# Graph attention layer followed by a top-two mixture-of-experts feed-forward block

A Trainium2 kernel in raw Bass, and a series of changes to it. Each change is traced through the code, then its result is given.

The kernel runs an attention layer over graph edges, then routes each of the 6400 padded tokens to two of eight experts and adds the weighted expert results to the residual. Each engine has its own block of instructions, and named semaphores order them; every DMA adds 16 to its semaphore. In the routing loop DVE computes a row for each pick, 6400 rows being set aside for each expert, and Pool scatters `x3` into `xsd` by those rows. SP then loads `xsd` tile by tile in 256-row tiles, and the expert results pass through `yst` into `ysd`, where the tiles are packed end to end. After `experts_done` Pool gathers two `ysd` rows per token into `cy`, and DVE weighs them and adds them to `cx`.

## The inputs

The reference program's inputs, by name, type and shape:

~~~text
x: float32 [6250, 256]
src: int32 [200000]
dst: int32 [200000]
L0_gnn_Wk: float32 [256, 256]
L0_gnn_bk: float32 [256]
L0_gnn_Wq: float32 [256, 256]
L0_gnn_bq: float32 [256]
L0_gnn_Wv: float32 [256, 256]
L0_gnn_bv: float32 [256]
L0_gnn_Wa: float32 [256, 256]
L0_gnn_ba: float32 [256]
L0_gnn_rel_att: float32 [8, 32, 32]
L0_gnn_rel_msg: float32 [8, 32, 32]
L0_gnn_rel_pri: float32 [8]
L0_gnn_skip: float32 []
L0_mix_kln_weight: float32 [8, 1, 32]
L0_mix_kln_bias: float32 [8, 1, 32]
L0_mix_vln_weight: float32 [8, 1, 32]
L0_mix_vln_bias: float32 [8, 1, 32]
L0_ffn_Wg: float32 [256, 8]
L0_ffn_bg: float32 [8]
L0_ffn_W1: float32 [8, 256, 1024]
L0_ffn_b1: float32 [8, 1024]
L0_ffn_W2: float32 [8, 1024, 256]
L0_ffn_b2: float32 [8, 256]
~~~

## The kernel

This version passes the check below. Parts that the changes do not touch are left out, as marked.

~~~python
from contextlib import ExitStack
import concourse.bass as bass
from concourse import mybir
F32 = mybir.dt.float32
I32 = mybir.dt.int32
U32 = mybir.dt.uint32
ALU = mybir.AluOpType
ACT = mybir.ActivationFunctionType
X = mybir.AxisListType.X
P = 128
N = 6250
E = 200000
D = 256
H = 8
DK = D // H
HALVES = D // P
NT = 50
RT = -(-N // P)
NP = NT * P
SLOTS = 8
GROUPS = 8
FAST = SLOTS * GROUPS
UNROLL = 3
BLOCKS = 13
EROWS = BLOCKS * P
SCHED = 512
SKIP = 65536.0
PASSES = -(-RT * GROUPS // UNROLL)
NEG = -1.0e30
LN_EPS = 1e-5
NE = 8
HID = 1024
HC = HID // P
TOK = 2 * P
NB = 5
CAP = NP
LEAST = -(-2 * NP // TOK)
MOST = LEAST + NE
TABLE = 64
PJ = 9
ATT = 30
SPL = 12
RTL = 18
def bcast(ap, dims):
    return ap.to_broadcast(dims)
def build(nc, a, out):
    kvd = nc.dram_tensor("kv_table", (NP, 2 * D), F32, kind="Internal").ap()
    xntd = nc.dram_tensor("xn_transposed", (NT, P, D), F32, kind="Internal").ap()
    aggd = nc.dram_tensor("aggregated", (NT, P, D), F32, kind="Internal").ap()
    rpd = nc.dram_tensor("row_pointers", ((NT + 1) * P, 1), I32, kind="Internal").ap()
    x2d = nc.dram_tensor("residual", (NP, D), F32, kind="Internal").ap()
    xsd = nc.dram_tensor("routed_rows", (NE * CAP + TOK, D), F32, kind="Internal").ap()
    ysd = nc.dram_tensor("expert_rows", (MOST * TOK, D), F32, kind="Internal").ap()
    schedd = nc.dram_tensor("schedule", (SCHED, 1), I32, kind="Internal").ap()
    with ExitStack() as root:
        root.enter_context(nc.allow_non_contiguous_dma(reason="columns of a few thousand entries, once"))
        def sb(ctx, name, shape, dt=F32):
            return ctx.enter_context(nc.sbuf_tensor(name, shape, dt))
        def pb(ctx, name, shape, dt=F32):
            return ctx.enter_context(nc.psum_tensor(name, shape, dt))
        def sem(name):
            return root.enter_context(nc.semaphore(name))
        ident = sb(root, "ident", [P, P])
        ones = sb(root, "ones", [P, P])
        a_fold = sb(root, "a_fold", [P, HALVES, D])
        mix_w = sb(root, "mix_w", [P, HALVES, P])
        aba = sb(root, "aba", [P, D])
        small = sb(root, "small", [P, 16])
        alpha = small[:, 0:1]
        two_minus_alpha = small[:, 1:2]
        eps_ln = small[:, 2:3]
# ... lines 72 to 187 left out
        b1r = sb(root, "b1r", [NE * HC, P])
        b2b = sb(root, "b2b", [P, NE, D])
        bgb = sb(root, "bgb", [P, NE])
        iota_i = sb(root, "iota_i", [P, NE], I32)
        iotae = sb(root, "iotae", [P, NE])
        region = sb(root, "region", [P, NE])
        below = sb(root, "below", [P, P])
        zrows = sb(root, "zrows", [P, 2, D])
        route_w = sb(root, "route_w", [P, NT, 2])
        rows_y = sb(root, "rows_y", [P, NT * 2])
        route_r = sb(root, "route_r", [P, NT, 2], I32)
        base = sb(root, "base", [P, NE])
        route_f = sb(root, "route_f", [P, 2, NT * 2])
        tf = sb(root, "tf", [P, 5, NE])
        ti = sb(root, "ti", [P, 4, NE], I32)
        fpos_ei = sb(root, "fpos_ei", [1, TABLE], I32)
        frow = sb(root, "frow", [1, 3, TABLE])
        trow = sb(root, "trow", [1, TABLE], I32)
        cidx = [sb(root, f"cidx{b}", [P, 2], I32) for b in range(2)]
        cy = [sb(root, f"cy{b}", [P, 2, D]) for b in range(2)]
        cx = [sb(root, f"cx{b}", [P, D]) for b in range(2)]
        rt = ExitStack()
        fx = sb(rt, "fx", [P, NB, D])
        fxnt = sb(rt, "fxnt", [P, NB, HALVES, P])
        fagg = sb(rt, "fagg", [P, NB, D])
        faggt = sb(rt, "faggt", [P, NB, HALVES, P])
        x2 = sb(rt, "x2", [P, NB, D])
        x3 = sb(rt, "x3", [P, NB, D])
        x3t = sb(rt, "x3t", [P, NB, HALVES, P])
        fst = sb(rt, "fst", [P, NB, 6])
        fmv = sb(rt, "fmv", [P, NB, 2])
        frs = sb(rt, "frs", [P, NB, 1])
        lg = sb(rt, "lg", [P, NB, NE])
        top = sb(rt, "top", [P, NB, 8])
        topi = sb(rt, "topi", [P, NB, 8], U32)
        topf = sb(rt, "topf", [P, NB, 8])
        gw = sb(rt, "gw", [P, NB, 4])
        pick = sb(rt, "pick", [P, 2, NB, NE])
        both = sb(rt, "both", [P, NB, NE])
# ... lines 227 to 229 left out
        rowi = sb(rt, "rowi", [P, 2, NB], I32)
        rt_ps = ExitStack()
        ps_r = pb(rt_ps, "ps_r", [P, NB + 1, D])
        ps_t2 = pb(rt_ps, "ps_t2", [P, NB + 1, D])
        ps_b = pb(rt_ps, "ps_b", [P, 512])
        rt_ps.close()
        rt.close()
        xp = ExitStack()
        xs = sb(xp, "xs", [P, 2, D])
        xst = sb(xp, "xst", [P, HALVES, TOK])
        hid = sb(xp, "hid", [P, HC, TOK])
        yst = sb(xp, "yst", [P, 2, D])
        xp_ps = ExitStack()
        ps_h = pb(xp_ps, "ps_h", [P, 4, 2, TOK])
        ps_y = pb(xp_ps, "ps_y", [P, 2, 512])
        ps_x = pb(xp_ps, "ps_x", [P, 2, D])
        xp_ps.close()
        xp.close()
        names = """pool_const w_in small_in first_in dve_pre dve_prj dve_att dve_pjl dve_attl dve_spt dve_spl dve_rtl dve_cbl
            c_free0 c_free1 cx_in0 cx_in1 cy_in0 cy_in1 cr0 cr1 out0 out1 dve_step act_pre pe_pre block_ready rows_in
            start_ready start_out end_in window_in sched_ready sched_out sched_in prep_done tables_ready pool_step
            pool_ready xnt_ready kvst_ready st_free xnt_out kv_out x2_free x_in0 x_in1 x_free var_ready std_ready xn_ready
            xt_ps hss_ready hstd_ready nh_ready proj_ps gram_ps mix_ready va_ready vb_ready half_summed summed o_idx
            o_winin o_kvidx o_gath o_sready o_pready o_vready o_sum att_done agg_out agg_ready left w_ffn w_ffns fx_in
            in_free agt_ps agt_sb res_ps var2 std2 x3_ready x3_ps x3_sb gate_ps gate_d gate_e both_ready rank_ps
            rows_ready scattered x2_ready x2_out route_done scat_free tab_ready zero_out xs_in xs_free xs_ps xs_sb h_ps
            h_sb y_ps y_used y_ready y_out y_free experts_done cidx_ready b1_ps b1_sb ffn_const""".split()
        S = {n: sem(n) for n in names}
        idx_ready = [sem(f"idx_ready{k}") for k in range(UNROLL)]
        gathered = [sem(f"gathered{k}") for k in range(UNROLL)]
        s_ready = [sem(f"s_ready{k}") for k in range(UNROLL)]
        p_ready = [sem(f"p_ready{k}") for k in range(UNROLL)]
        def chain(eng, s, i=0, per=0, first=0):
            n = [0]
            def link(ins, carry=False):
                n[0] += 1
                ins.then_inc(s, 1)
                eng.wait_ge(s, i * per + first + n[0])
                if carry:
                    eng.sem_inc(S["dve_step"], 1)
            link.n = n
            return link
        src_rows = a["src"]
        dst_rows = a["dst"]
        block = root.enter_context(nc.Block())
        def gather(pool, dst_ap, table, idx_ap, bound, s):
            pool.indirect_dma_start(out=dst_ap, out_offset=None, in_=table,
                                    in_offset=bass.IndirectOffsetOnAxis(ap=idx_ap, axis=0),
                                    bounds_check=bound, oob_is_err=False).then_inc(s, 16)
        def pool_wait(pool, s, value):
            pool.wait_ge(s, value)
            pool.sem_inc(S["pool_step"], 1)
        @block.sync
        def _(sp):
            sp.dma_start(first[:, :], dst_rows.rearrange("(j q) c -> q j c", q=P)[:, :, 0]).then_inc(S["first_in"], 16)
            for n, w in enumerate(("Wq", "Wk", "Wv", "Wa")):
                sp.dma_start(w_raw[:, n], a["L0_gnn_" + w].rearrange("(c p) n -> p c n", p=P)).then_inc(S["w_in"], 16)
            for n, b in enumerate(("bq", "bk", "bv")):
                sp.dma_start(b_col[:, n], a["L0_gnn_" + b].rearrange("(c p) -> p c", p=P)).then_inc(S["small_in"], 16)
            sp.dma_start(aba[:, :], a["L0_gnn_ba"].partition_broadcast(P)).then_inc(S["small_in"], 16)
            sp.wait_ge(S["pool_const"], 5)
            for n, r in enumerate(("rel_att", "rel_msg")):
                for h in range(H):
                    o = DK * (h % 4)
                    sp.dma_start(rel[o:o + DK, n, h // 4, o:o + DK], a["L0_gnn_" + r][h]).then_inc(S["small_in"], 16)
            for h in range(H):
                o = DK * (h % 4)
                sp.dma_start(pri[o:o + DK, h // 4:h // 4 + 1],
                             a["L0_gnn_rel_pri"][h:h + 1].partition_broadcast(DK)).then_inc(S["small_in"], 16)
            sp.dma_start(alpha, a["L0_gnn_skip"].partition_broadcast(P)).then_inc(S["small_in"], 16)
            for t, nme in ((kln_wc, "kln_weight"), (kln_bc, "kln_bias")):
                sp.dma_start(t[:, :], a["L0_mix_" + nme].rearrange("(c p) -> p c", p=P)).then_inc(S["small_in"], 16)
            for t, nme in ((vln_wb, "vln_weight"), (vln_bb, "vln_bias")):
                sp.dma_start(t[:, :], a["L0_mix_" + nme].partition_broadcast(P)).then_inc(S["small_in"], 16)
            sp.wait_ge(S["start_ready"], 1)
            sp.dma_start(rpd.rearrange("(t p) o -> p (t o)", p=P), start_i[:, :]).then_inc(S["start_out"], 16)
            sp.wait_ge(S["start_out"], 16)
            sp.dma_start(end_i[:, :], rpd[1:NP + 1, :].rearrange("(t p) o -> p (t o)", p=P)).then_inc(S["end_in"], 16)
            sp.wait_ge(S["sched_ready"], 1)
            sp.dma_start(schedd.rearrange("(c p) w -> p c w", p=P), sch_i[:, :, :]).then_inc(S["sched_out"], 16)
            sp.wait_ge(S["sched_out"], 16)
            sp.dma_start(sched[:, :], schedd.rearrange("(a f) w -> a (f w)", a=1)).then_inc(S["sched_in"], 16)
            sp.wait_ge(S["prep_done"], 1)
            with sp.Fori(0, NT // 2) as i:
                sp.wait_ge(S["x_free"], i + 1)
                for b in range(2):
                    sp.dma_start(xt[:, b, :], a["x"][bass.ds((2 * i + b) * P, P), :]).then_inc(S[f"x_in{b}"], 16)
            sp.wait_ge(S["att_done"], 1)
            sp.dma_start(aggd.rearrange("t p f -> p t f"), acc[:, :, :]).then_inc(S["agg_out"], 16)
            sp.wait_ge(S["agg_out"], 16)
            sp.wait_ge(S["left"], 3)
            sp.sem_inc(S["agg_ready"], 1)
            sp.dma_start(wg[:, :, :], a["L0_ffn_Wg"].rearrange("(c p) n -> p c n", p=P)).then_inc(S["w_ffns"], 16)
            sp.dma_start(b1r[:, :], a["L0_ffn_b1"].rearrange("e (c p) -> (e c) p", p=P)).then_inc(S["w_ffns"], 16)
            sp.dma_start(bgb[:, :], a["L0_ffn_bg"].partition_broadcast(P)).then_inc(S["w_ffns"], 16)
            sp.dma_start(b2b[:, :, :], a["L0_ffn_b2"].partition_broadcast(P)).then_inc(S["w_ffns"], 16)
            def load(i):
                sp.dma_start(fagg[:, :, :], aggd[bass.ds(NB * i, NB)].rearrange("t p f -> p t f")).then_inc(S["fx_in"], 16)
                sp.dma_start(fxnt[:, :, :, :], xntd[bass.ds(NB * i, NB)].rearrange("t p (c f) -> p t c f", c=HALVES))\
                    .then_inc(S["fx_in"], 16)
                sp.dma_start(fx[:, :, :], a["x"][bass.ds(NB * P * i, NB * P), :].rearrange("(t p) f -> p t f", p=P))\
                    .then_inc(S["fx_in"], 16)
            def store(i):
                sp.wait_ge(S["x2_ready"], i + 1)
                sp.dma_start(x2d[bass.ds(NB * P * i, NB * P), :].rearrange("(t p) f -> p t f", p=P), x2[:, :, :])\
                    .then_inc(S["x2_out"], 16)
                sp.wait_ge(S["x2_out"], 16 * i + 16)
                sp.sem_inc(S["x2_free"], 1)
            sp.sem_inc(S["x2_free"], 1)
            load(0)
            for e in range(NE):
                sp.dma_start(w1[:, e], a["L0_ffn_W1"][e].rearrange("(c p) n -> p c n", p=P)).then_inc(S["w_ffn"], 16)
                sp.dma_start(w2[:, e], a["L0_ffn_W2"][e].rearrange("(c p) n -> p c n", p=P)).then_inc(S["w_ffn"], 16)
            with sp.Fori(0, NT // NB - 1) as i:
                sp.wait_ge(S["in_free"], i + 1)
                load(i + 1)
                store(i)
            store(NT // NB - 1)
            sp.wait_ge(S["tab_ready"], 1)
            for e in range(NE):
                row = sp.value_load(ti[0:1, 2, e:e + 1], min_val=0, max_val=NE * CAP)
                sp.dma_start(xsd[bass.ds(row, TOK), :].rearrange("(b p) f -> p b f", p=P), zrows[:, :, :])\
                    .then_inc(S["zero_out"], 16)
            for t in range(LEAST, MOST):
                sp.dma_start(ysd[t * TOK:(t + 1) * TOK, :].rearrange("(b p) f -> p b f", p=P), zrows[:, :, :])\
                    .then_inc(S["zero_out"], 16)
            sp.wait_ge(S["zero_out"], 16 * (NE + MOST - LEAST))
            sp.wait_ge(S["route_done"], 3)
            def tile_row(f):
                return sp.value_load(trow[0:1, bass.ds(f, 1)], min_val=0, max_val=NE * CAP - TOK)
            def load_rows(f):
                sp.wait_ge(S["xs_free"], f + 1)
                sp.dma_start(xs[:, :, :], xsd[bass.ds(tile_row(f), TOK), :].rearrange("(b p) f -> p b f", p=P))\
                    .then_inc(S["xs_in"], 16)
            tiles = sp.value_load(ti[0:1, 3, 0:1], min_val=NE, max_val=MOST)
            sp.sem_inc(S["y_free"], 1)
            load_rows(0)
            with sp.Fori(0, tiles) as f:
                load_rows(f + 1)
                sp.wait_ge(S["y_ready"], f + 1)
                sp.dma_start(ysd[bass.ds(f * TOK, TOK), :].rearrange("(b p) f -> p b f", p=P), yst[:, :, :])\
                    .then_inc(S["y_out"], 16)
                sp.wait_ge(S["y_out"], 16 * f + 16)
                sp.sem_inc(S["y_free"], 1)
            sp.sem_inc(S["experts_done"], 1)
            with sp.Fori(0, NT // 2) as i:
                for b in range(2):
                    sp.wait_ge(S[f"c_free{b}"], i + 1)
                    sp.dma_start(cx[b][:, :], x2d[bass.ds((2 * i + b) * P, P), :]).then_inc(S[f"cx_in{b}"], 16)
            sp.wait_ge(S["out0"], 16 * (NT // 2))
            sp.wait_ge(S["out1"], 16 * (NT // 2))
        @block.gpsimd
        def _(pool):
            g = nc.gpsimd
            g.memset(ident[:, :], 0.0).then_inc(S["pool_const"], 1)
            g.memset(ones[:, :], 1.0).then_inc(S["pool_const"], 1)
            g.memset(rel[:, :, :, :], 0.0).then_inc(S["pool_const"], 1)
            g.iota(node_i[:, :], [[P, NT]], base=0, channel_multiplier=1).then_inc(S["pool_const"], 1)
            g.iota(slot_i[:, :], [[1, FAST]], base=0, channel_multiplier=0).then_inc(S["pool_const"], 1)
            g.iota(fpos_i[:, :], [[P, SCHED // P]], base=0, channel_multiplier=1).then_inc(S["pool_const"], 1)
            g.iota(k3_i[:, :], [[UNROLL, SCHED]], base=0, channel_multiplier=0).then_inc(S["pool_const"], 1)
            g.memset(upto[:, :], 1.0).then_inc(S["pool_const"], 1)
            g.memset(head_mask[:, :], 1.0).then_inc(S["pool_const"], 1)
            g.memset(start_i[:, NT:NT + 1], E).then_inc(S["pool_const"], 1)
            pool.wait_ge(S["pool_const"], 10)
            g.affine_select(out=ident[:, :], in_=ident[:, :], compare_op=ALU.not_equal, fill=1.0, base=0,
                            pattern=[[-1, P]], channel_multiplier=1).then_inc(S["pool_const"], 1)
            g.affine_select(out=upto[:, :], in_=upto[:, :], compare_op=ALU.is_ge, fill=0.0, base=0,
                            pattern=[[1, NT]], channel_multiplier=-1).then_inc(S["pool_const"], 1)
            hm = head_mask[:, :].rearrange("p (h d) -> p h d", h=4)
            g.affine_select(out=hm, in_=hm, compare_op=ALU.is_ge, fill=0.0, base=0,
                            pattern=[[-DK, 4], [0, DK]], channel_multiplier=1).then_inc(S["pool_const"], 1)
            pool.wait_ge(S["pool_const"], 13)
            g.affine_select(out=hm, in_=hm, compare_op=ALU.is_ge, fill=0.0, base=DK - 1,
# ... lines 404 to 424 left out
            for s in range(SLOTS):
                g.memset(iota8[:, s:s + 1], float(s)).then_inc(S["pool_ready"], 1)
            pool.wait_ge(S["pool_ready"], UNROLL + SLOTS)
            pool.wait_ge(S["tables_ready"], 1)
            passes = pool.value_load(counts[0:1, 0:1], min_val=1, max_val=PASSES)
            with pool.Fori(0, passes) as i:
                for k in range(UNROLL):
                    pool_wait(pool, idx_ready[k], i + 1)
                    pool_wait(pool, S["vb_ready"], UNROLL * i + k + 1)
                    for s in range(SLOTS):
                        gather(pool, kv[k][:, s, :], kvd, idx[k][:, s:s + 1], N - 1, gathered[k])
            flag = pool.value_load(counts[0:1, 1:2], min_val=0, max_val=1)
            with pool.If(flag > 0):
                with pool.Fori(0, NT) as t:
                    n = pool.value_load(over_n[0:1, bass.ds(t, 1)], min_val=1, max_val=E // SLOTS + 1)
                    n0 = pool.value_load(over_n[0:1, bass.ds(t + NT, 1)], min_val=0, max_val=E // SLOTS + NT)
                    with pool.Fori(0, n) as i:
                        pool_wait(pool, S["o_idx"], n0 + i + 1)
                        gather(pool, o_win[:, :], src_rows, o_posi[:, 0:1], E, S["o_winin"])
                        pool_wait(pool, S["o_kvidx"], n0 + i + 1)
                        for s in range(SLOTS):
                            gather(pool, kv[0][:, s, :], kvd, idx[0][:, s:s + 1], N - 1, S["o_gath"])
            pool.sem_inc(S["left"], 1)
            pool.wait_ge(S["agg_ready"], 1)
            g.iota(iota_i[:, :], [[1, NE]], base=0, channel_multiplier=0).then_inc(S["ffn_const"], 1)
            g.iota(fpos_ei[:, :], [[1, TABLE]], base=0, channel_multiplier=0).then_inc(S["ffn_const"], 1)
            g.memset(zrows[:, :, :], 0.0).then_inc(S["ffn_const"], 1)
            g.memset(below[:, :], 1.0).then_inc(S["ffn_const"], 1)
            pool.wait_ge(S["ffn_const"], 4)
            g.affine_select(out=below[:, :], in_=below[:, :], compare_op=ALU.is_ge, fill=0.0, base=-1,
                            pattern=[[1, P]], channel_multiplier=-1).then_inc(S["ffn_const"], 1)
            pool.sem_inc(S["scat_free"], 1)
            with pool.Fori(0, NT // NB) as i:
                pool_wait(pool, S["rows_ready"], i + 1)
                for b in range(NB):
                    for j in range(2):
                        pool.indirect_dma_start(out=xsd, out_offset=bass.IndirectOffsetOnAxis(ap=rowi[:, j, b:b + 1], axis=0),
                                                in_=x3[:, b, :], in_offset=None, bounds_check=NE * CAP - 1,
                                                oob_is_err=False).then_inc(S["scattered"], 16)
                pool_wait(pool, S["scattered"], 32 * NB * i + 32 * NB)
                pool.sem_inc(S["scat_free"], 1)
            pool.sem_inc(S["route_done"], 1)
            pool.wait_ge(S["experts_done"], 1)
            with pool.Fori(0, NT // 2) as i:
                for b in range(2):
                    pool_wait(pool, S["cidx_ready"], 2 * i + b + 1)
                    for j in range(2):
                        gather(pool, cy[b][:, j, :], ysd, cidx[b][:, j:j + 1], MOST * TOK - 1, S[f"cy_in{b}"])
        @block.tensor
        def _(pe):
            mm = nc.tensor.matmul
            pe.wait_ge(S["dve_pre"], 1)
            for c in range(4):
                w = min(512, EROWS - 512 * c)
                ins = mm(ps_first[:, c, 0:w], ones[:, :], spread[:, 512 * c:512 * c + w], start=True, stop=True)
            ins.then_inc(S["pe_pre"], 1)
            pe.wait_ge(S["w_in"], 64)
            pe.wait_ge(S["small_in"], 16 * 33)
            pe.wait_ge(S["dve_pre"], 2)
            for half in range(HALVES):
                cin = slice(half * P, (half + 1) * P)
                for hc in range(HALVES):
                    for n in range(3):
                        r = qdiag[:, hc] if n == 0 else rel[:, n - 1, hc]
                        ins = mm(ps_w[:, n, half * D + hc * P:half * D + (hc + 1) * P], w_raw[:, n, hc, cin], r,
                                 start=True, stop=True)
            ins.then_inc(S["pe_pre"], 1)
            for half in range(HALVES):
                cin = slice(half * P, (half + 1) * P)
                for hc in range(HALVES):
                    ins = mm(ps_small[:, half * D + hc * P:half * D + (hc + 1) * P], w_raw[:, 3, hc, cin], adiag[:, :],
                             start=True, stop=True)
            ins.then_inc(S["pe_pre"], 1)
            pe.wait_ge(S["dve_pre"], 3)
            for n in range(3):
                for hc in range(HALVES):
                    r = qdiag[:, hc] if n == 0 else rel[:, n - 1, hc]
                    ins = mm(ps_w[:, n, hc * P:(hc + 1) * P], bcast(b_col[:, n, hc:hc + 1], [P, P]), r,
                             start=True, stop=True)
            ins.then_inc(S["pe_pre"], 1)
            pe.wait_ge(S["dve_pre"], 4)
            nc.tensor.transpose(ps_small[0:NT, 0:P], deg_f[:, :], ident[:, :]).then_inc(S["pe_pre"], 1)
            pe.wait_ge(S["dve_pre"], 5)
            mm(ps_small[:, 128:128 + NT], bcast(tng[:, 0:1], [NT, P]), upto[:, :], start=True, stop=True)
            mm(ps_small[:, 192:192 + NT], bcast(tng[:, 0:1], [NT, P]), ident[0:NT, 0:NT], start=True, stop=True)
            mm(ps_small[:, 256:256 + NT], bcast(tng[:, 1:2], [NT, P]), upto[:, :], start=True, stop=True)
            mm(ps_small[:, 320:320 + NT], bcast(tng[:, 1:2], [NT, P]), ident[0:NT, 0:NT], start=True, stop=True)
            mm(ps_small[:, 384:385], bcast(tng[:, 3:4], [NT, P]), ones[0:NT, 0:1], start=True, stop=True)\
                .then_inc(S["pe_pre"], 1)
            pe.wait_ge(S["prep_done"], 1)
            mm(ps_g[:, :], zeros[:, 0:P], zeros[:, :], start=True, stop=False, skip_group_check=True).then_inc(S["gram_ps"], 1)
            with pe.Fori(0, NT // 2) as i:
                for b in range(2):
# ... lines 518 to 539 left out
            def add_slots(k, slots):
                for s in slots:
                    ins = mm(ps_sum[k][:, 0:D], ident[:, :], wv[:, s * D:(s + 1) * D], start=(s == 0), stop=(s == SLOTS - 1))
                return ins
            def add_group(k, n):
                pe.wait_ge(S["va_ready"], n + 1)
                add_slots(k, range(SLOTS // 2)).then_inc(S["half_summed"], 1)
                pe.wait_ge(S["vb_ready"], n + 3)
                add_slots(k, range(SLOTS // 2, SLOTS)).then_inc(S["summed"], 1)
# ... lines 549 to 601 left out
            def turn(f):
                pe.wait_ge(S["xs_in"], 16 * f + 16)
                for b in range(2):
                    for c in range(HALVES):
                        ins = nc.tensor.transpose(ps_x[:, c, b * P:(b + 1) * P], xs[:, b, c * P:(c + 1) * P], ident[:, :])
                ins.then_inc(S["xs_ps"], 1)
# ... lines 608 to 648 left out
            def exponentials(k, done):
                for h in range(H):
                    col = ex[k][:, h::H]
                    ac(col, col, ACT.Exp, bias=nmax[k][:, h:h + 1], accum_out=zsum[k][:, h:h + 1])
                ac(corr[k][:, :], corr[k][:, :], ACT.Exp).then_inc(done, 1)
            def stage(k, entry):
                place = act.value_load(sched[0:1, bass.ds(entry, 1)], min_val=0, max_val=NT * GROUPS - 1)
                nc.scalar.copy(idx[k][:, :], idx_tab[:, bass.ds(place * SLOTS, SLOTS)]).then_inc(idx_ready[k], 1)
# ... lines 657 to 692 left out
            def turned(f):
                act.wait_ge(S["xs_ps"], f + 1)
                ac(xst[:, :, :], ps_x[:, :, :], ACT.Copy).then_inc(S["xs_sb"], 1)
# ... lines 696 to 718 left out
        def _(dve):
# ... lines 720 to 873 left out
            def column(tab, t, w):
                return tab[:, bass.ds(t, 1), :].rearrange("p a f -> p (a f)")
            def e3(k):
                return ex[k][:, :].rearrange("p (s h) -> p s h", s=SLOTS)
            def heads(ap):
                return ap.rearrange("p (h d) -> p h d", h=H)
            def times_q(k, t):
                return tt(prod[:, :].rearrange("p (s f) -> p s f", s=SLOTS), kv[k][:, :, 0:D],
                          bcast(qtab[:, bass.ds(t, 1), :], [P, SLOTS, D]), ALU.mult)
            def scores(k):
                return red(ex[k][:, :], prod[:, :].rearrange("p (a d) -> p a d", d=DK), X, ALU.add)
            def mask(k, neg):
                return tt(e3(k), e3(k), bcast(neg.unsqueeze(2), [P, SLOTS, H]), ALU.add)
            def minus_max(k):
                return red(hneg[k][:, :], e3(k).rearrange("p s h -> p h s"), X, ALU.max, negate=True)
            def running(k, t):
                return tt(nmax[k][:, :], hneg[k][:, :], column(m_tab, t, H), ALU.min)
            def rescale(k, t):
                return tt(corr[k][:, :], nmax[k][:, :], column(m_tab, t, H), ALU.subtract)
            def keep_max(k, t):
                return ts(column(m_tab, t, H), nmax[k][:, :], 1.0, None, ALU.mult)
            def weigh(k, part):
                sl = slice(part * SLOTS // 2, (part + 1) * SLOTS // 2)
                return tt(wv[:, :].rearrange("p (s h d) -> p s h d", s=SLOTS, h=H)[:, sl],
                          kv[k][:, sl, D:2 * D].rearrange("p s (h d) -> p s h d", h=H),
                          bcast(e3(k)[:, sl].unsqueeze(3), [P, SLOTS // 2, H, DK]), ALU.mult)
            def z_scale(k, t):
                return tt(column(z_tab, t, H), column(z_tab, t, H), corr[k][:, :], ALU.mult)
            def z_add(k, t):
                return tt(column(z_tab, t, H), column(z_tab, t, H), zsum[k][:, :], ALU.add)
            def acc_scale(k, t):
                o3 = heads(column(acc, t, D))
                return tt(o3, o3, bcast(corr[k][:, :].unsqueeze(2), [P, H, DK]), ALU.mult)
            def acc_add(k, t):
                return tt(column(acc, t, D), column(acc, t, D), ps_sum[k][:, 0:D], ALU.add)
            def group(entry):
                return dve.value_load(sched[0:1, bass.ds(entry, 1)], min_val=0, max_val=NT * GROUPS - 1)
            def tile_of(place):
                return place // GROUPS
# ... lines 913 to 921 left out
                def step(ins):
                    ins.then_inc(S["dve_attl"], 1)
                    n[0] += 1
                    return n[0]
                def after(m):
                    dve.wait_ge(S["dve_attl"], i * ATT + m)
# ... lines 928 to 1020 left out
            with dve.Fori(0, NT // NB) as i:
# ... lines 1022 to 1032 left out
                for b in tiles_b:
                    ins = v.bn_aggr(fmv[:, b, :], fst[:, b, :])
                ins.then_inc(S["var2"], 1)
                dve.wait_ge(S["std2"], i + 1)
                ln(v.reciprocal(frs[:, :, :], frs[:, :, :]))
                dve.wait_ge(S["scat_free"], i + 1)
                for b in tiles_b:
                    ins = ts(x3[:, b, :], x2[:, b, :], fmv[:, b, 0:1], frs[:, b, :], ALU.subtract, ALU.mult)
                ins.then_inc(S["x3_ready"], 1)
                dve.wait_ge(S["gate_ps"], i + 1)
                ln(tt(lg[:, :, :], ps_b[:, 0:NB * NE].rearrange("p (b e) -> p b e", b=NB),
                      bcast(bgb[:, :].unsqueeze(1), [P, NB, NE]), ALU.add), carry=True)
# ... lines 1045 to 1047 left out
                for b in tiles_b:
                    ins = v.max_index(topi[:, b, :], top[:, b, :], lg[:, b, :])
                tt(gw[:, :, 0:1], top[:, :, 1:2], top[:, :, 0:1], ALU.subtract).then_inc(S["gate_d"], 1)
                dve.wait_ge(S["gate_d"], i + 1)
                ln(v.tensor_copy(topf[:, :, :], topi[:, :, :]))
                for j in range(2):
                    ins = tt(pick[:, j], bcast(iotae[:, :].unsqueeze(1), [P, NB, NE]),
                             bcast(topf[:, :, j:j + 1], [P, NB, NE]), ALU.is_equal)
                ln(ins)
                tt(both[:, :, :], pick[:, 0], pick[:, 1], ALU.add).then_inc(S["both_ready"], 1)
                dve.wait_ge(S["gate_e"], i + 1)
                ln(ts(gw[:, :, 2:3], gw[:, :, 1:2], 1.0, None, ALU.add))
                ln(v.reciprocal(gw[:, :, 3:4], gw[:, :, 2:3]))
                v.tensor_copy(route_w[:, bass.ds(NB * i, NB), 0:1], gw[:, :, 3:4])
                tt(route_w[:, bass.ds(NB * i, NB), 1:2], gw[:, :, 1:2], gw[:, :, 3:4], ALU.mult)
                dve.wait_ge(S["rank_ps"], i + 1)
                for b in tiles_b:
                    tt(posn[:, b, :], ps_b[:, 64 + b * NE:64 + (b + 1) * NE], base[:, :], ALU.add)
                    ln(tt(base[:, :], ps_b[:, 128 + b * NE:128 + (b + 1) * NE], base[:, :], ALU.add))
                ln(tt(posn[:, :, :], posn[:, :, :], bcast(region[:, :].unsqueeze(1), [P, NB, NE]), ALU.add))
                for j in range(2):
                    ins = tt(prow[:, j], pick[:, j], posn[:, :, :], ALU.mult)
                ln(ins)
                ln(red(rowf[:, :, :], prow[:, :, :, :], X, ALU.add))
                v.tensor_copy(route_f[:, 0, bass.ds(2 * NB * i, 2 * NB)].rearrange("p (t j) -> p j t", j=2), rowf[:, :, :])
                v.tensor_copy(rowi[:, :, :], rowf[:, :, :]).then_inc(S["rows_ready"], 1)
                assert ln.n[0] == RTL, ln.n[0]
            cnt, tn, tend, gain, zr = (tf[:, j, :] for j in range(5))
            dve.wait_ge(S["rows_ready"], NT // NB)
            link(ts(cnt, base[:, :], float(TOK - 1), None, ALU.add))
            link(v.tensor_copy(ti[:, 0, :], cnt))
            link(ts(ti[:, 1, :], ti[:, 0, :], TOK.bit_length() - 1, None, ALU.logical_shift_right))
            link(v.tensor_copy(tn, ti[:, 1, :]))
            link(ts(tn, tn, 1.0, None, ALU.max))
            link(v.tensor_tensor_scan(tend, ones[:, 0:NE], tn, 0.0, ALU.mult, ALU.add))
            link(ts(gain, tn, -float(TOK), float(CAP), ALU.mult, ALU.add))
            link(tt(zr, region[:, :], base[:, :], ALU.add))
            v.tensor_copy(ti[:, 0, :], tn)
            v.tensor_copy(ti[:, 2, :], zr)
            v.tensor_copy(ti[:, 3, 0:1], tend[:, NE - 1:NE])
            link(tt(ti[:, 1, :], tend, tn, ALU.subtract))
            pos_f, row_f, add_f = (frow[0:1, j, :] for j in range(3))
            link(v.tensor_copy(pos_f, fpos_ei[:, :]))
            link(ts(row_f, pos_f, float(TOK), None, ALU.mult))
            for e in range(NE - 1):
                link(ts(add_f, pos_f, tend[0:1, e:e + 1], gain[0:1, e:e + 1], ALU.is_ge, ALU.mult))
                link(tt(row_f, row_f, add_f, ALU.add))
            link(ts(add_f, pos_f, tend[0:1, NE - 1:NE], None, ALU.is_lt))
            link(tt(row_f, row_f, add_f, ALU.mult))
            link(v.tensor_copy(trow[:, :], row_f))
            dve.sem_inc(S["route_done"], 1)
            dve.sem_inc(S["tab_ready"], 1)
            for e in range(NE - 1):
                link(ts(route_f[:, 1, :], route_f[:, 0, :], float(CAP * (e + 1)), gain[:, e:e + 1], ALU.is_ge, ALU.mult))
                if e == 0:
                    link(tt(rows_y[:, :], route_f[:, 0, :], route_f[:, 1, :], ALU.subtract))
                else:
                    link(tt(rows_y[:, :], rows_y[:, :], route_f[:, 1, :], ALU.subtract))
            link(v.tensor_copy(route_r[:, :, :].rearrange("p t j -> p (t j)"), rows_y[:, :]))
            dve.sem_inc(S["y_used"], 2)
            dve.wait_ge(S["route_done"], 3)
            for e in range(NE):
                n = dve.value_load(ti[0:1, 0, e:e + 1], min_val=1, max_val=CAP // TOK)
                n0 = dve.value_load(ti[0:1, 1, e:e + 1], min_val=0, max_val=TABLE - 1)
                with dve.Fori(0, n) as i:
                    f = n0 + i
                    dve.wait_ge(S["y_free"], f + 1)
                    for b in pairs:
                        dve.wait_ge(S["y_ps"], 2 * f + b + 1)
                        tt(yst[:, b, :], ps_y[:, b, 0:D], b2b[:, e, :], ALU.add).then_inc(S["y_used"], 1)
                    dve.wait_ge(S["y_used"], 2 * f + 4)
                    dve.sem_inc(S["y_ready"], 1)
            dve.wait_ge(S["experts_done"], 1)
            dve.sem_inc(S["c_free0"], 1)
            dve.sem_inc(S["c_free1"], 1)
            def combine(b, i):
                dve.wait_ge(S[f"cy_in{b}"], 32 * i + 32)
                dve.wait_ge(S[f"cx_in{b}"], 16 * i + 16)
                for j in range(2):
                    w = route_w[:, bass.ds(2 * i + b, 1), j:j + 1].rearrange("p a j -> p (a j)")
                    stt(cx[b][:, :], cy[b][:, j, :], w, cx[b][:, :], ALU.mult, ALU.add)\
                        .then_inc(S["dve_cbl" if j == 0 else f"cr{b}"], 1)
                    if j == 0:
                        dve.wait_ge(S["dve_cbl"], 2 * i + b + 1)
                dve.wait_ge(S[f"cr{b}"], i + 1)
            def next_rows(b, t):
                v.tensor_copy(cidx[b][:, :], route_r[:, bass.ds(t, 1), :].rearrange("p a j -> p (a j)"))\
                    .then_inc(S["cidx_ready"], 1)
            next_rows(0, 0)
            next_rows(1, 1)
# ... lines 1138 to 1143 left out
def kernel(**inputs):
# ... lines 1145 to 1156 left out
    dram = {k: nc.dram_tensor(k, v.shape, mybir.dt.from_np(v.dtype), kind="ExternalInput").ap() for k, v in arrays.items()}
    out = nc.dram_tensor("out", (NP, D), F32, kind="ExternalOutput").ap()
# ... lines 1159 to 1162 left out
~~~

## The check

Each version is built for the chip and then run in the instruction-level simulator with its race detector on. The run must end, and the outputs must be finite and agree with the reference within bounds. A version can fail by a data race (a PSUM bank conflict among them), a semaphore race, a deadlock, NaN or inf, wrong values, a read of memory that it has not written, or a refusal by the build. The simulator fills memory that was never written with NaN and refuses most reads of bytes that still belong to an earlier tile.

## Change 1, to the kernel above

~~~diff
--- before.py
+++ after.py
@@ -350,10 +350,7 @@
                 row = sp.value_load(ti[0:1, 2, e:e + 1], min_val=0, max_val=NE * CAP)
                 sp.dma_start(xsd[bass.ds(row, TOK), :].rearrange("(b p) f -> p b f", p=P), zrows[:, :, :])\
                     .then_inc(S["zero_out"], 16)
-            for t in range(LEAST, MOST):
-                sp.dma_start(ysd[t * TOK:(t + 1) * TOK, :].rearrange("(b p) f -> p b f", p=P), zrows[:, :, :])\
-                    .then_inc(S["zero_out"], 16)
-            sp.wait_ge(S["zero_out"], 16 * (NE + MOST - LEAST))
+            sp.wait_ge(S["zero_out"], 16 * NE)
             sp.wait_ge(S["route_done"], 3)
             def tile_row(f):
                 return sp.value_load(trow[0:1, bass.ds(f, 1)], min_val=0, max_val=NE * CAP - TOK)
~~~

The change drops the stores of `zrows` into the `ysd` tiles from `LEAST` to `MOST` and lowers the `zero_out` wait to `16 * NE`. Two things are to be checked: whether every `ysd` row that the gathers into `cy` read has been written by a store from `yst`, and whether the new `zero_out` wait equals the total of the increments that remain.

`tn` is each expert's tile count: `base` plus 255, shifted right by eight, raised to at least 1. `tend` sums it, and SP loads the last sum as `tiles`. `with sp.Fori(0, tiles) as f:` stores 256 rows of `yst` at `f * TOK`, so rows 0 to 256 * `tiles` - 1 are written, and each trip waits for `y_out` before `experts_done`, for which Pool waits. `rows_y` takes a row and subtracts `gain`, 6400 - 256 * `tn`, for each expert before its own. Position p of an expert becomes 256 times the earlier experts' tiles plus p, with p under 256 times its own. Every gathered index names a stored row; the zeroed tiles were overwritten or unnamed.

`zero_out` now gets 16 from each of the eight `xsd` stores, 128 in all, and `sp.wait_ge(S["zero_out"], 16 * NE)` asks for 128. The Trainium skill (DMA: Bandwidth & Descriptors) states that only a full 16 means landed data; the full sum leaves no store short.

Verdict: it passes the check.

Result: the version passed the check.

## Change 2, to the kernel above

~~~diff
--- before.py
+++ after.py
@@ -245,15 +245,14 @@
         ps_x = pb(xp_ps, "ps_x", [P, 2, D])
         xp_ps.close()
         xp.close()
-        names = """pool_const w_in small_in first_in dve_pre dve_prj dve_att dve_pjl dve_attl dve_spt dve_spl dve_rtl dve_cbl
-            c_free0 c_free1 cx_in0 cx_in1 cy_in0 cy_in1 cr0 cr1 out0 out1 dve_step act_pre pe_pre block_ready rows_in
-            start_ready start_out end_in window_in sched_ready sched_out sched_in prep_done tables_ready pool_step
-            pool_ready xnt_ready kvst_ready st_free xnt_out kv_out x2_free x_in0 x_in1 x_free var_ready std_ready xn_ready
-            xt_ps hss_ready hstd_ready nh_ready proj_ps gram_ps mix_ready va_ready vb_ready half_summed summed o_idx
-            o_winin o_kvidx o_gath o_sready o_pready o_vready o_sum att_done agg_out agg_ready left w_ffn w_ffns fx_in
-            in_free agt_ps agt_sb res_ps var2 std2 x3_ready x3_ps x3_sb gate_ps gate_d gate_e both_ready rank_ps
-            rows_ready scattered x2_ready x2_out route_done scat_free tab_ready zero_out xs_in xs_free xs_ps xs_sb h_ps
-            h_sb y_ps y_used y_ready y_out y_free experts_done cidx_ready b1_ps b1_sb ffn_const""".split()
+        names = """pool_const w_in small_in first_in dve_pre dve_prj dve_att dve_pjl dve_attl dve_spt dve_spl dve_rtl dve_cbl c_free0 c_free1 cx_in0 cx_in1 cy_in0 cy_in1 cr0 cr1 out0 out1 dve_step act_pre pe_pre
+            block_ready rows_in start_ready start_out end_in window_in sched_ready sched_out sched_in prep_done
+            tables_ready pool_step pool_ready
+            xnt_ready kvst_ready st_free xnt_out kv_out x2_free x_in0 x_in1 x_free var_ready std_ready xn_ready xt_ps hss_ready hstd_ready
+            nh_ready proj_ps gram_ps x_loaded prj_stored gram_done mix_ready
+            va_ready vb_ready half_summed summed o_idx o_winin o_kvidx o_gath o_sready o_pready o_vready o_sum att_done agg_out agg_ready left
+            w_ffn w_ffns fx_in in_free agt_ps agt_sb res_ps var2 std2 x3_ready x3_ps x3_sb gate_ps gate_d gate_e both_ready rank_ps rows_ready scattered x2_ready x2_out route_done scat_free
+            tab_ready dve_tab zero_out xs_in xs_free xs_ps xs_sb h_ps h_sb hid_done y_ps y_used y_ready y_out y_free experts_done cx_in cidx_ready cy_in out_ready outd b1_ps b1_sb ffn_const""".split()
         S = {n: sem(n) for n in names}
         idx_ready = [sem(f"idx_ready{k}") for k in range(UNROLL)]
         gathered = [sem(f"gathered{k}") for k in range(UNROLL)]
@@ -1069,41 +1068,34 @@
                     ins = tt(prow[:, j], pick[:, j], posn[:, :, :], ALU.mult)
                 ln(ins)
                 ln(red(rowf[:, :, :], prow[:, :, :, :], X, ALU.add))
-                v.tensor_copy(route_f[:, 0, bass.ds(2 * NB * i, 2 * NB)].rearrange("p (t j) -> p j t", j=2), rowf[:, :, :])
+                v.tensor_copy(route_r[:, bass.ds(NB * i, NB), :].rearrange("p t j -> p j t"), rowf[:, :, :])
                 v.tensor_copy(rowi[:, :, :], rowf[:, :, :]).then_inc(S["rows_ready"], 1)
                 assert ln.n[0] == RTL, ln.n[0]
-            cnt, tn, tend, gain, zr = (tf[:, j, :] for j in range(5))
+            cnt, tn, tend, gain, zr = (tf[0:1, j, :] for j in range(5))
             dve.wait_ge(S["rows_ready"], NT // NB)
-            link(ts(cnt, base[:, :], float(TOK - 1), None, ALU.add))
-            link(v.tensor_copy(ti[:, 0, :], cnt))
-            link(ts(ti[:, 1, :], ti[:, 0, :], TOK.bit_length() - 1, None, ALU.logical_shift_right))
-            link(v.tensor_copy(tn, ti[:, 1, :]))
+            link(ts(cnt, base[0:1, :], float(TOK - 1), None, ALU.add))
+            link(v.tensor_copy(ti[0:1, 0, :], cnt))
+            link(ts(ti[0:1, 1, :], ti[0:1, 0, :], TOK.bit_length() - 1, None, ALU.logical_shift_right))
+            link(v.tensor_copy(tn, ti[0:1, 1, :]))
             link(ts(tn, tn, 1.0, None, ALU.max))
-            link(v.tensor_tensor_scan(tend, ones[:, 0:NE], tn, 0.0, ALU.mult, ALU.add))
+            link(v.tensor_tensor_scan(tend, ones[0:1, 0:NE], tn, 0.0, ALU.mult, ALU.add))
             link(ts(gain, tn, -float(TOK), float(CAP), ALU.mult, ALU.add))
-            link(tt(zr, region[:, :], base[:, :], ALU.add))
-            v.tensor_copy(ti[:, 0, :], tn)
-            v.tensor_copy(ti[:, 2, :], zr)
-            v.tensor_copy(ti[:, 3, 0:1], tend[:, NE - 1:NE])
-            link(tt(ti[:, 1, :], tend, tn, ALU.subtract))
+            link(tt(zr, region[0:1, :], base[0:1, :], ALU.add))
+            v.tensor_copy(ti[0:1, 0, :], tn)
+            v.tensor_copy(ti[0:1, 2, :], zr)
+            v.tensor_copy(ti[0:1, 3, 0:1], tend[:, NE - 1:NE])
+            link(tt(ti[0:1, 1, :], tend, tn, ALU.subtract))
             pos_f, row_f, add_f = (frow[0:1, j, :] for j in range(3))
             link(v.tensor_copy(pos_f, fpos_ei[:, :]))
             link(ts(row_f, pos_f, float(TOK), None, ALU.mult))
             for e in range(NE - 1):
-                link(ts(add_f, pos_f, tend[0:1, e:e + 1], gain[0:1, e:e + 1], ALU.is_ge, ALU.mult))
+                link(ts(add_f, pos_f, tend[:, e:e + 1], gain[:, e:e + 1], ALU.is_ge, ALU.mult))
                 link(tt(row_f, row_f, add_f, ALU.add))
-            link(ts(add_f, pos_f, tend[0:1, NE - 1:NE], None, ALU.is_lt))
+            link(ts(add_f, pos_f, tend[:, NE - 1:NE], None, ALU.is_lt))
             link(tt(row_f, row_f, add_f, ALU.mult))
             link(v.tensor_copy(trow[:, :], row_f))
             dve.sem_inc(S["route_done"], 1)
             dve.sem_inc(S["tab_ready"], 1)
-            for e in range(NE - 1):
-                link(ts(route_f[:, 1, :], route_f[:, 0, :], float(CAP * (e + 1)), gain[:, e:e + 1], ALU.is_ge, ALU.mult))
-                if e == 0:
-                    link(tt(rows_y[:, :], route_f[:, 0, :], route_f[:, 1, :], ALU.subtract))
-                else:
-                    link(tt(rows_y[:, :], rows_y[:, :], route_f[:, 1, :], ALU.subtract))
-            link(v.tensor_copy(route_r[:, :, :].rearrange("p t j -> p (t j)"), rows_y[:, :]))
             dve.sem_inc(S["y_used"], 2)
             dve.wait_ge(S["route_done"], 3)
             for e in range(NE):
~~~

The change writes `route_r` directly from `rowf`, removes the later pass that computes `rows_y`, narrows the `tf` and `ti` arithmetic to partition 0, and lengthens `names`. Two things are to be checked: whether every remaining reader of `ti`, `tend` and `gain` needs partition 0 alone, and whether the rows in `route_r` name the `ysd` rows where the stores from `yst` put each token's result.

Apart from the narrowed arithmetic itself, the printed readers of `ti` are `value_load` calls on `ti[0:1, ...]`: SP takes entries 2 and 3, DVE takes 0 and 1. `tend` and `gain` feed `add_f`, which lies on `frow[0:1, j, :]`. The pass that used `gain` on all partitions is gone, so partition 0 is enough here.

`rowf` also goes to `rowi`, by which Pool scatters `x3` into `xsd`. There each expert owns 6400 rows: `trow` adds `gain`, 6400 - 256 * `tn`, for every earlier expert, so expert e's first tile is loaded from row 6400 * e. SP stores the result of tile f at row 256 * f of `ysd`, tiles packed end to end. An `xsd` row is the matching `ysd` row only if each earlier expert has 25 tiles. `tiles` is at most 58, so from expert 3 on this never holds: those rows begin at 19200, above the bound 14847. For experts 1 and 2, a shorter predecessor makes the index name another row. For those picks `combine` does not weigh the token's expert outputs.

Verdict: it gives wrong values.

Result: the version gave wrong values.

~~~text
output 0 (6250, 256): relative error 1.417e+00 (under 2e-2 is asked for); farthest at (2166, 83): 130.59579467773438 for -3.198004722595215
~~~

## Change 3, to the kernel above

~~~diff
--- before.py
+++ after.py
@@ -50,7 +50,7 @@
     rpd = nc.dram_tensor("row_pointers", ((NT + 1) * P, 1), I32, kind="Internal").ap()
     x2d = nc.dram_tensor("residual", (NP, D), F32, kind="Internal").ap()
     xsd = nc.dram_tensor("routed_rows", (NE * CAP + TOK, D), F32, kind="Internal").ap()
-    ysd = nc.dram_tensor("expert_rows", (MOST * TOK, D), F32, kind="Internal").ap()
+    ysd = nc.dram_tensor("expert_rows", (NE * CAP, D), F32, kind="Internal").ap()
     schedd = nc.dram_tensor("schedule", (SCHED, 1), I32, kind="Internal").ap()
     with ExitStack() as root:
         root.enter_context(nc.allow_non_contiguous_dma(reason="columns of a few thousand entries, once"))
~~~

The change declares `ysd` with `NE * CAP` rows in place of `MOST * TOK`, and leaves its stores and gathers as they are. Two things are to be checked: whether the gathers into `cy` read only `ysd` rows that the `yst` or `zrows` stores have written, and whether the offsets `f * TOK` and the bound `MOST * TOK - 1` agree with the new shape.

SP writes zeros into tiles 50 to 57 of `ysd` and waits for all 16 * 16 counts of `zero_out`. It then stores `yst` into tiles 0 to `tiles` - 1, waiting for `y_out` in each trip, and `tiles` is between 50 and 58 because 12800 picks fill 50 tiles and eight experts add at most one each. Rows 0 to 14847 are thus written before `experts_done`, for which Pool waits. Rows 14848 to 51199 get no store. The gathers take rows named by `cidx`, and `rows_y` packs an expert's positions behind the earlier experts' tiles, so each index is below 256 * `tiles`. No unwritten row is named.

A row still holds D = 256 floats, so row r starts at the same offset in either shape. The last slice `ysd[bass.ds(f * TOK, TOK), :]` has f at most 57 and ends at row 14848 of 51200. The bound 14847 lies inside the table and exactly at the end of the written part. The larger table takes 50 MiB of HBM.

Verdict: it passes the check.

Result: the version passed the check.
